# A change to a kernel

A Trainium2 kernel in raw Bass. Each change is traced through the code before it is run; then its result is given, and at the end why.

## The inputs

From the reference program:

~~~python
kernel_name = 'mk_seq_preln_d1_jaxref_r8_f7b0b5'
_drawn_inputs = setup_inputs
def setup_inputs(seed: int=0):
    np.random.seed(seed)
    _w = jnp.asarray
    def _L0_attn_setup():
        import jax, jax.numpy as jnp
        import numpy as np
        import math
        DIM, NHEAD, WINDOW = (128, 16, 128)
        DK = DIM // NHEAD
        key = jax.random.key(seed)
        k1, k2, k3 = jax.random.split(key, 3)
        x = jax.random.normal(k1, (4, 256, DIM), dtype=jnp.float32)
        w_qkv = jax.random.normal(k2, (3 * DIM, DIM), dtype=jnp.float32) * (1.0 / math.sqrt(DIM))
        w_proj = jax.random.normal(k3, (DIM, DIM), dtype=jnp.float32) * (1.0 / math.sqrt(DIM))
        return {'x': x, 'w_qkv': w_qkv, 'w_proj': w_proj}
    _L0_attn_in = _L0_attn_setup()
    def _L0_ffn_setup():
        import jax, jax.numpy as jnp
        import numpy as np
        TOPK = 8
        BN_EPS = 1e-05
        key = jax.random.key(seed)
        ks = jax.random.split(key, 5)
        b, n, d = (2, 128, 128)
        h, nk, kd = (8, 32, 128)
        ne = nk * nk
        scale = 0.02
        return {'inputs': jax.random.normal(ks[0], (b, n, d), jnp.float32), 'gamma': jnp.ones((d,), jnp.float32), 'beta': jnp.zeros((d,), jnp.float32), 'w_q': jax.random.normal(ks[1], (2 * h * kd, d), jnp.float32) * scale, 'keys': jax.random.normal(ks[2], (h, nk, 2, kd), jnp.float32) * scale, 'key_in': jax.random.normal(ks[3], (ne, d), jnp.float32) * scale, 'key_out': jax.random.normal(ks[4], (ne, d), jnp.float32) * scale}
    _L0_ffn_in = _L0_ffn_setup()
    _d = {'L0_attn_x': _L0_attn_in['x'], 'L0_attn_w_qkv': _L0_attn_in['w_qkv'], 'L0_attn_w_proj': _L0_attn_in['w_proj'], 'L0_ffn_gamma': _L0_ffn_in['gamma'], 'L0_ffn_beta': _L0_ffn_in['beta'], 'L0_ffn_w_q': _L0_ffn_in['w_q'], 'L0_ffn_keys': _L0_ffn_in['keys'], 'L0_ffn_key_in': _L0_ffn_in['key_in'], 'L0_ffn_key_out': _L0_ffn_in['key_out']}
    _x0 = _d['L0_attn_x']
    _d['L0_attn_x'] = jax.random.normal(jax.random.fold_in(jax.random.key(seed), 1), (16, 512, 128), dtype=_x0.dtype)
    del _x0
    return _d
def setup_inputs(seed=0):
    import zlib
    import numpy as np
    out = dict(_drawn_inputs(seed))
    spreads = {'L0_ffn_gamma': (1.0, 0.6), 'L0_ffn_beta': (0.0, 0.8)}
    factors = {'L0_ffn_w_q': 8.0, 'L0_ffn_keys': 8.0, 'L0_ffn_key_in': 8.0, 'L0_ffn_key_out': 8.0}
    for name, (base, spread) in spreads.items():
        noise = np.random.default_rng([zlib.crc32(name.encode()), seed]).standard_normal(out[name].shape)
        drawn = base * np.exp(spread * noise) if base else spread * noise
        out[name] = jnp.asarray(drawn.astype(out[name].dtype))
    for name, factor in factors.items():
        out[name] = (out[name] * factor).astype(out[name].dtype)
    return out
~~~

## The kernel

This version passes the check below. Parts that the changes do not touch are left out, as marked.

~~~python
from contextlib import ExitStack
import numpy as np
import concourse.bass as bass
from concourse import mybir
F32 = mybir.dt.float32
BF16 = mybir.dt.bfloat16
ACT = mybir.ActivationFunctionType
ALU = mybir.AluOpType
AX = mybir.AxisListType
P = 128
SEQS = 16
T = 512
TILES = T // P
H = 16
DK = P // H
EPS = 1e-5
TERMS = 9
KQ = TERMS * DK
SHIFT = 3
HT = H // 2 * TILES
TWO_ONES = float(np.array([0x3F803F80], np.uint32).view(np.float32)[0])
SLOT_V = 32
SLOT_PT = 1280
VSLOT = ((6, 1), (10, 1), (14, 1), (2, 2))
ASLOT = (3, 8)
VSUB = TILES * H // 2 * SLOT_V
def attention(nc, ctx, x, w_qkvT, w_projT, identb, band, w_q, keysT, idf, bnst, KM, extra, x1_out, x2T_out, first):
    def sb(name, shape, dt=F32):
        return ctx.enter_context(nc.sbuf_tensor(name, shape, dt))
    def ps(name, shape, dt=F32):
        return ctx.enter_context(nc.psum_tensor(name, shape, dt))
    def sem(name):
        return ctx.enter_context(nc.semaphore(name))
    xs = x.rearrange("(s i p) c -> s p i c", i=TILES, p=P)
    x1s = x1_out.rearrange("(s i p) c -> s p i c", i=TILES, p=P)
    x2Ts = x2T_out.rearrange("c (s n) -> s c n", n=T)
    q_parts = nc.dram_tensor("q_parts", (3, P, T), BF16, kind="Internal").ap()
    k_parts = nc.dram_tensor("k_parts", (3, P, T), BF16, kind="Internal").ap()
    m_parts = nc.dram_tensor("m_parts", (3, H, T), BF16, kind="Internal").ap()
    wq = sb("wq", [P, 3 * P])
    wp = sb("wp", [P, P])
    WQF = sb("WQF", [P, 2 * FH, P])
    KT = sb("KT", [P, 2 * FH * NK])
# ... lines 44 to 58 left out
    Q = [sb(f"Q{b}", [P, H, T], BF16) for b in range(2)]
    K = [sb(f"K{b}", [P, H, T], BF16) for b in range(2)]
    V = [sb(f"V{b}", [P, 2 * VSUB + SLOT_V]) for b in range(2)]
# ... lines 62 to 64 left out
    PT = sb("PT", [P, 8, SLOT_PT])
    U = [sb(f"U{b}", [P, 2, T]) for b in range(2)]
    rec = sb("rec", [P, 2, 2 * H])
    A = sb("A", [P, TILES, P])
    AT = sb("AT", [P, T])
# ... lines 70 to 76 left out
    SX = ps("SX", [P, 2, 256])
    SY = ps("SY", [P, 2, 512])
    TX = ps("TX", [P, 2, 256])
    TY = ps("TY", [P, 2, 512])
    PV = ps("PV", [P, T])
    MB = ps("MB", [P, TILES, P])
# ... lines 83 to 91 left out
    S = {n: sem("a_" + n) for n in names}
    def steps(eng, do):
        for t in (-1, 0, 1):
            do(t, t)
        with eng.Fori(0, 6) as i:
            do(i * 2 + 2, 2)
            do(i * 2 + 3, 3)
        for t in (14, 15, 16, 17):
            do(t, t)
    SHARED = [(1, "mt1", -1, "max_rest", 2, 2), (3, "att0", -2, "att_normed", 2, 1), (4, "xnT", 1, "xnT_ready", 1, 1),
# ... lines 102 to 104 left out
    ORDER = [n for _, n, *_ in SHARED]
    def bank_free(pe, name, t, c):
        at = ORDER.index(name)
        for back in range(1, len(SHARED) + 1):
            j, dt = (at - back) % len(SHARED), -1 if back > at else 0
            _, _, off, sname, per, nth = SHARED[j]
            if 0 <= c + dt + off < SEQS:
                pe.wait_ge(S[sname], (t + dt + off) * per + nth)
                return
    def await_(eng, semaphore, count):
        eng.wait_ge(semaphore, count)
        eng.sem_inc(S["waits_passed"], 1)
    def v_slots(b):
        x = VSUB + SLOT_V // 2
        return V[b][:, 0:2 * x].rearrange("p (s x) -> p s x", s=2)[:, :, 0:VSUB].rearrange("p s (m w) -> p s m w", w=SLOT_V)
# ... lines 120 to 132 left out
        def back(t, half_, b):
            hs = slice(8 * half_, 8 * half_ + 8)
            to = S["heads_0_7_loaded"] if half_ == 0 else S["heads_8_15_loaded"]
            for a in range(3):
                sp.dma_start(K[b][24 * a:24 * a + 24, hs, :],
                             k_parts.rearrange("a (d h) n -> (a d) h n", h=H)[:, hs, :]).then_inc(to, 16)
                for e in range(3):
                    r = 24 * a + 8 * e
                    sp.dma_start(Q[b][r:r + 8, hs, :],
                                 q_parts[a].rearrange("(d h) n -> d h n", h=H)[:, hs, :]).then_inc(to, 16)
        def shift_rows(t, half_, b):
            hs = slice(8 * half_, 8 * half_ + 8)
            sp.dma_start(m_parts[:, hs, :].rearrange("r h (i n) -> (h i) r n", n=P), mp[:, :, :]).then_inc(S["max_parts_stored"], 16)
            await_(sp, S["max_parts_stored"], 16 * (2 * t + half_ + 1))
            sp.dma_start(Q[b][KQ:KQ + 3, hs, :], m_parts[:, hs, :]).then_inc(S["max_rows_loaded"], 16)
# ... lines 148 to 195 left out
    def _(pool):
        nc.gpsimd.memset(half[:, :], -0.5).then_inc(S["v_pads_set"], 1)
        for b in range(2):
            nc.gpsimd.memset(V[b][:, :], 0.0).then_inc(S["v_pads_set"], 1)
        pool.wait_ge(S["v_pads_set"], 3)
        for b in range(2):
            nc.gpsimd.memset(v_slots(b)[:, :, :, DK:DK + 1], 1.0).then_inc(S["v_pads_set"], 1)
        def mask(out, pairs, stop_low):
            s = 1 if stop_low else -1
            return nc.gpsimd.affine_select(out=out, in_=out, compare_op=ALU.is_ge, fill=0.0, base=0,
                                           pattern=([[0, 2]] if pairs else []) + [[s, P]], channel_multiplier=-s)
        def step(t, c):
            for h in range(H):
                if h == 1 and 0 <= c + 1 < SEQS:
                    pool.wait_ge(S["x_variance"], t + 2)
                    nc.gpsimd.tensor_tensor(rs[:, :], ve[:, :], half[:, :], ALU.pow).then_inc(S["x_rstd"], 1)
                if 0 <= c - 1 < SEQS:
                    pt = PT[:, h % 8, :]
                    y = pt[:, 512:1280].rearrange("p (j n) -> p j n", j=2)
                    await_(pool, S["outer_exp"], (t - 1) * H + h + 1)
                    mask(pt[:, 128:256], False, False).then_inc(S["exp_masked"], 1)
                    mask(pt[:, 256:384], False, True).then_inc(S["exp_masked"], 1)
                    await_(pool, S["inner_exp"], (t - 1) * H + h + 1)
                    mask(y[:, :, 0:128], True, True).then_inc(S["exp_masked"], 1)
                    mask(y[:, :, 256:384], True, False).then_inc(S["exp_masked"], 1)
                if h == 13 and 0 <= c - 2 < SEQS:
                    pool.wait_ge(S["x1_variance"], t - 1)
                    nc.gpsimd.tensor_tensor(trs[:, :], te[:, :], half[:, :], ALU.pow).then_inc(S["x1_rstd"], 1)
        steps(pool, step)
    @block.scalar
    def _(act):
        act.wait_ge(S["v_pads_set"], 5)
        def step(t, c):
            b = c % 2
            for h in range(H):
# ... lines 231 to 234 left out
                if h == 4 and 0 <= c + 1 < SEQS:
                    act.wait_ge(S["xn_turned"], t + 2)
                    if c - 1 >= 0:
                        act.wait_ge(S["v_product"], t)
                    nc.scalar.copy(xnT[1 - b][:, :].rearrange("p (i n) -> p i n", n=P), MB[:, :, :]).then_inc(S["xnT_ready"], 1)
                for hh, nm, src, dst, r, sc in ((5, "q", MB, qp, rq, DK ** -0.5), (7, "k", MB, kp, rk, 1.0)):
                    if h == hh and 0 <= c + 1 < SEQS:
# ... lines 242 to 245 left out
                    if h == hh + 1 and 0 <= c + 1 < SEQS:
                        act.wait_ge(S[nm + "_rest"], t + 2)
                        nc.scalar.copy(dst[:, 1, :], r[:, :]).then_inc(S[nm + "_part2"], 1)
                if h == 8 and c == -1:
                    act.wait_ge(S["keys_merged"], 1)
                    nc.scalar.copy(KM[:, :], MB[:, :, :].rearrange("p i n -> p (i n)")).then_inc(S["keys_copied"], 1)
                if h == 13 and 0 <= c < SEQS:
                    act.wait_ge(S["v_product"], t + 1)
                    if c >= 2:
                        act.wait_ge(S["values_product"], (t - 1) * 4)
                    nc.scalar.copy(v_slots(b)[:, :, :, 0:DK], MB[:, :, :].rearrange("p (s i) (m d) -> p s (i m) d", s=2, d=DK)).then_inc(S["v_ready"], 1)
                for g, (sl, ds_) in enumerate(VSLOT):
                    if g % 2 and h == sl and 0 <= c - ds_ < SEQS:
                        act.wait_ge(S["values_product"], (t - ds_) * 4 + g + 1)
                        if c - ds_ >= 2:
                            act.wait_ge(S["att_turned"], (t - ds_ - 1) * 2)
                        nc.scalar.copy(U[(c - ds_) % 2][:, g // 2, :], PV[:, :]).then_inc(S["values_copied"], 1)
                if h == 11 and 0 <= c - 2 < SEQS:
                    act.wait_ge(S["attT_product"], t - 1)
                    nc.scalar.copy(AT[:, :].rearrange("p (i n) -> p i n", n=P), MB[:, :, :]).then_inc(S["attT_copied"], 1)
                if h == 15 and 0 <= c - 2 < SEQS:
                    act.wait_ge(S["x2_turned"], t - 1)
                    if c - 2 >= 1:
                        act.wait_ge(S["x2T_stored"], 16 * (t - 2))
                        act.wait_ge(S["bn_stats_ready"], t - 2)
                    nc.scalar.copy(X2T[:, :].rearrange("p (i n) -> p i n", n=P), MB[:, :, :]).then_inc(S["x2T_ready"], 1)
                if 0 <= c - 1 < SEQS:
                    pt = PT[:, h % 8, :]
# ... lines 274 to 277 left out
                    elif c - 1 >= 1:
                        act.wait_ge(S["values_product"], (t - 2) * 4 + 2 + h // 4 + 1)
                    nc.scalar.activation(pt[:, 0:512], TX[:, :, :].rearrange("p j n -> p (j n)"), ACT.Exp).then_inc(S["outer_exp"], 1)
                    act.wait_ge(S["inner_scoresT"], n)
                    nc.scalar.activation(pt[:, 512:1280].rearrange("p (j n) -> p j n", j=2), TY[:, :, 0:384], ACT.Exp).then_inc(S["inner_exp"], 1)
        def shift(s, nth):
            act.wait_ge(S["maxima_turned"], s * 2 + nth)
            prev = (s * 2 + nth - 1)
            if not isinstance(prev, int) or prev >= 1:
                act.wait_ge(S["max_rows_loaded"], prev * 16)
            nc.scalar.mul(mp[:, 0, :], MB[0:HT, 0, :], -1.0).then_inc(S["max_part1"], 1)
            act.wait_ge(S["max_rest"], s * 2 + nth)
            nc.scalar.copy(mp[:, 1, :], rm[:, :]).then_inc(S["max_part2"], 1)
        steps(act, step)
    @block.vector
    def _(dve):
        def stats(part, s, src, a6, av, ae, s1, s2, to):
            if part == 0:
                for i in range(TILES):
                    nc.vector.bn_stats(a6[:, i, :], src[:, i, :]).then_inc(s1, 1)
                return
            await_(dve, s1, (s + 1) * TILES)
            for i in range(TILES):
                nc.vector.bn_aggr(av[:, i, :], a6[:, i, :]).then_inc(s2, 1)
            dve.wait_ge(s2, (s + 1) * TILES)
            nc.vector.tensor_scalar(ae[:, :], av[:, :, 1], EPS, None, ALU.add).then_inc(to, 1)
        def norm(src, av, r, dst, to):
            for i in range(TILES):
                o = nc.vector.tensor_scalar(dst[:, i, :], src[:, i, :], av[:, i, 0:1], r[:, i:i + 1], ALU.subtract, ALU.mult)
            o.then_inc(to, 1)
        def shift(s, nth):
            dve.wait_ge(S["max_part1"], s * 2 + nth)
            nc.vector.scalar_tensor_tensor(out=rm[:, :], in0=MB[0:HT, 0, :], scalar=-1.0, in1=mp[:, 0, :],
                                           op0=ALU.mult, op1=ALU.subtract).then_inc(S["max_rest"], 1)
            dve.wait_ge(S["max_part2"], s * 2 + nth)
            nc.vector.tensor_tensor(mp[:, 2, :], rm[:, :], mp[:, 1, :], ALU.subtract).then_inc(S["max_part3"], 1)
        def step(t, c):
            b = c % 2
            for h in range(H):
                if 0 <= c < SEQS:
# ... lines 318 to 321 left out
                    if h == 8 and c >= 1:
                        dve.wait_ge(S["maxima_turned"], t * 2)
                    nc.vector.tensor_reduce(mx[:, h, 0:4:3], SX[:, :, :], AX.X, ALU.max).then_inc(S["outer_maxima"], 1)
                    dve.wait_ge(S["inner_scores"], n)
                    nc.vector.tensor_reduce(mx[:, h, 1:3], SY[:, :, 0:384], AX.X, ALU.max).then_inc(S["inner_maxima"], 1)
                if h == 1 and 0 <= c - 1 < SEQS:
                    shift(t - 1, 2)
# ... lines 329 to 343 left out
                for hh, nm, dst, r, sc in ((5, "q", qp, rq, DK ** -0.5), (7, "k", kp, rk, 1.0)):
                    if h == hh and 0 <= c + 1 < SEQS:
                        dve.wait_ge(S[nm + "_part1"], t + 2)
                        nc.vector.scalar_tensor_tensor(out=r[:, :].rearrange("p (i n) -> p i n", n=P), in0=MB[:, :, :], scalar=sc,
                                                       in1=dst[:, 0, :].rearrange("p (i n) -> p i n", n=P),
                                                       op0=ALU.mult, op1=ALU.subtract).then_inc(S[nm + "_rest"], 1)
                    if h == hh + 1 and 0 <= c + 1 < SEQS:
                        dve.wait_ge(S[nm + "_part2"], t + 2)
                        nc.vector.tensor_tensor(dst[:, 2, :], r[:, :], dst[:, 1, :], ALU.subtract).then_inc(S[nm + "_part3"], 1)
                for i, sl in enumerate(ASLOT):
                    if h == sl and 0 <= c - 2 < SEQS:
# ... lines 355 to 359 left out
                        nc.vector.tensor_tensor(A[:, 2 * i:2 * i + 2, :].rearrange("p i (h d) -> p (i h) d", d=DK), hv[:, :, 0:DK],
                                                rec[:, i, :].unsqueeze(2).broadcast_to([P, 2 * H, DK]), ALU.mult).then_inc(S["att_normed"], 1)
                if h == 12 and 0 <= c - 2 < SEQS:
                    dve.wait_ge(S["projected"], t - 1)
                    dve.wait_ge(S["residual_loaded"], 16 * (t - 1))
                    if c - 2 >= 1:
                        dve.wait_ge(S["x1_stored"], 16 * (t - 2))
                    nc.vector.tensor_tensor(X1[:, :, :], MB[:, :, :], xres[:, :, :], ALU.add).then_inc(S["x1_ready"], 1)
                if h == 13 and 0 <= c - 2 < SEQS:
                    dve.wait_ge(S["x1_ready"], t - 1)
# ... lines 370 to 374 left out
            if 0 <= c - 2 < SEQS:
                dve.wait_ge(S["x2T_ready"], t - 1)
                nc.vector.bn_stats(bnst[:, t - 2, :] if isinstance(t, int) else bnst[:, bass.ds(t - 2, 1), :].rearrange("p o n -> p (o n)"), X2T[:, :]).then_inc(S["bn_stats_ready"], 1)
        steps(dve, step)
    @block.tensor
    def _(pe):
        pe.wait_ge(S["consts_loaded"], 80)
        pe.wait_ge(S["v_pads_set"], 5)
        HI, LO = bandb[:, 0:P], bandb[:, P:2 * P]
        def scores(t, c, h):
# ... lines 385 to 387 left out
            if h == 8:
                pe.wait_ge(S["heads_8_15_loaded"], 192 * (t + 1))
            def tile(out, i, k0, k1, clear=True):
                pe.matmul(out, Q[b][0:KQ, h, i * P:(i + 1) * P], K[b][0:KQ, h, k0 * P:k1 * P],
                          start=clear, stop=False, skip_group_check=True)
            def outside(out, band_):
                return pe.matmul(out, idb[:, :], band_, start=False, stop=True, skip_group_check=True)
# ... lines 395 to 406 left out
        def scoresT(t, c, h):
            s = t - 1
            b, n = (c - 1) % 2, s * H + h + 1
            R = KQ + SHIFT
# ... lines 411 to 414 left out
            def tile(out, j, q0, q1):
                return pe.matmul(out[:, 0:(q1 - q0) * P], K[b][0:R, h, j * P:(j + 1) * P], Q[b][0:R, h, q0 * P:q1 * P],
                                 start=True, stop=True, skip_group_check=True)
# ... lines 418 to 425 left out
        SPAN = [(0, 0, 2), (512, 0, 3), (896, 1, 4), (256, 2, 4)]
# ... lines 427 to 440 left out
        def step(t, c):
            b = c % 2
            for h in range(H):
                if 0 <= c < SEQS:
                    scores(t, c, h)
                if h == 1 and 0 <= c - 1 < SEQS:
                    bank_free(pe, "mt1", t, c)
                    pe.wait_ge(S["inner_maxima"], t * H)
                    pe.transpose(MB[0:HT, 0, :], mx[:, 8:16, :].rearrange("p h i -> p (h i)"), idf[:, :]).then_inc(S["maxima_turned"], 1)
                if h == 9 and 0 <= c < SEQS:
                    bank_free(pe, "mt0", t, c)
                    pe.wait_ge(S["inner_maxima"], t * H + 8)
                    pe.transpose(MB[0:HT, 0, :], mx[:, 0:8, :].rearrange("p h i -> p (h i)"), idf[:, :]).then_inc(S["maxima_turned"], 1)
                if h == 4 and 0 <= c + 1 < SEQS:
                    bank_free(pe, "xnT", t, c)
# ... lines 456 to 459 left out
                if h == 5 and 0 <= c + 1 < SEQS:
                    bank_free(pe, "q", t, c)
                    pe.wait_ge(S["xnT_ready"], t + 2)
                    pe.matmul(MB[:, :, :], wq[:, 0:P], xnT[1 - b][:, :], start=True, stop=True).then_inc(S["q_product"], 1)
                if h == 7 and 0 <= c + 1 < SEQS:
                    bank_free(pe, "k", t, c)
                    pe.matmul(MB[:, :, :], wq[:, P:2 * P], xnT[1 - b][:, :], start=True, stop=True).then_inc(S["k_product"], 1)
                if h == 8 and c == -1:
                    pe.wait_ge(S["memory_loaded"], 16 * (2 + len(extra) - 1))
                    pe.wait_ge(S["k_rest"], 1)
                    mb = MB[:, :, :].rearrange("p i n -> p (i n)")
                    for g in range(2 * FH):
                        o = pe.matmul(mb[:, g * NK:(g + 1) * NK], WQF[:, g, :], KT[:, g * NK:(g + 1) * NK], start=True, stop=True)
                    o.then_inc(S["keys_merged"], 1)
                    pe.wait_ge(S["keys_copied"], 1)
                if h == 13 and 0 <= c < SEQS:
                    bank_free(pe, "v", t, c)
                    for i in range(TILES):
                        o = pe.matmul(MB[:, :, :].rearrange("p (s i) n -> p s (i n)", s=2)[:, :, i * P // 2:(i + 1) * P // 2],
# ... lines 479 to 510 left out
GROUPS = 16
GT = 4
GN = GT * P
FH = 8
NK = 32
NE = NK * NK
BLK = NE // P
TOPK = 8
CAND = 20
RING = 16
WRING = 8
BURST = ((), (), (), (), (0, 1, 2, 3, 4, 5), (), (6,), (7,))
EVEN = ((0,), (), (1, 2), (3,), (4, 5), (), (6,), (7,))
SIM0 = 2
SLOT_A, SLOT_OUT, SLOT_SIM, SLOT_B = 0, 2, 4, 6
COPY_B, COPY_A, COPY_OUT, COPY_SIM = 1, 3, 5, 7
def ffn(nc, ctx, x1, x2T, KM, key_in, key_out, gb, ident, bnst, first, out):
    def sb(name, shape, dt=F32):
        return ctx.enter_context(nc.sbuf_tensor(name, shape, dt))
    def ps(name, shape, dt=F32):
        return ctx.enter_context(nc.psum_tensor(name, shape, dt))
    def sem(name):
        return ctx.enter_context(nc.semaphore(name))
# ... lines 534 to 540 left out
    ab = sb("ab", [P, 2])
    X2T = [first[1], sb("X2T1", [P, GN])]
    X1 = [first[0], sb("X11", [P, GT, P])]
    BNT = [sb(f"BNT{b}", [P, GN]) for b in range(2)]
    GE = [sb(f"GE{b}", [P, BLK, GN]) for b in range(2)]
    OUT = [sb(f"OUT{b}", [P, GT, P]) for b in range(2)]
    SIM = [sb(f"SIM{b}", [P, 2, FH, NK]) for b in range(4)]
    M8Y = [sb(f"M8Y{b}", [P, FH, TOPK]) for b in range(2)]
    CD = sb("CD", [P, FH, CAND])
    D8 = sb("D8", [P, FH, TOPK])
    E8 = sb("E8", [P, FH, TOPK])
    Z = sb("Z", [P, FH])
    LZ = sb("LZ", [P, FH])
    NB = [sb(f"NB{b}", [P, FH]) for b in range(2)]
    SUM = [sb(f"SUM{b}", [P, NE]) for b in range(RING)]
    W = [sb(f"W{b}", [P, NE]) for b in range(WRING)]
    CT = [sb(f"CT{b}", [P, BLK, P]) for b in range(2)]
    E = [ps(f"E{b}", [P, NE]) for b in range(2)]
    WT = ps("WT", [P, BLK, P])
    MB = ps("MB2", [P, GN])
    SMALL = ps("SMALL", [P, 4, FH, TOPK])
    M8X = [SMALL[:, b, :, :] for b in range(2)]
    TOP = [SMALL[:, 2 + b, :, :] for b in range(2)]
    names = ("waits_passed half_set bn_mean bn_variance bn_rstd bn_coef x1_loaded x2T_loaded bn_rows "
             "sim_product sim_copied pair_sums exp_ready weights_masked weights_turned "
             "experts_weighted out_product out_copied expert_product expert_copied gelu_ready "
             "out_stored ranked candidates top_ready top_less_max top_exp exp_sum log_sum bias_ready").split()
    S = {n: sem("f_" + n) for n in names}
    def steps(eng, do):
        do(0, 0, True)
        do(1, 1, True)
        with eng.Fori(1, GROUPS // 2 - 1) as i:
            do(i * 2, 0, True)
            do(i * 2 + 1, 1, True)
        do(GROUPS - 2, 0, True)
        do(GROUPS - 1, 1, False)
    def wait_pos(eng, s, v):
        if not isinstance(v, int) or v > 0:
            eng.wait_ge(s, v)
    def await_(eng, semaphore, count):
        eng.wait_ge(semaphore, count)
        eng.sem_inc(S["waits_passed"], 1)
    block = ctx.enter_context(nc.Block())
    @block.sync
    def _(sp):
        sp.sem_inc(S["x2T_loaded"], 16)
        sp.sem_inc(S["x1_loaded"], 16)
        def group(g, b, more):
            real = not (isinstance(g, int) and g == 0)
            if more:
                await_(sp, S["x2T_loaded"], (g + 1) * 16)
                if real:
                    await_(sp, S["bn_rows"], g)
                    await_(sp, S["expert_copied"], g * BLK)
                sp.dma_start(X2T[1 - b][:, :], x2Tg[g + 1]).then_inc(S["x2T_loaded"], 16)
            if real:
                store(g - 1, 1 - b)
            if more:
                await_(sp, S["x1_loaded"], (g + 1) * 16)
                sp.dma_start(X1[1 - b][:, :, :], x1g[g + 1]).then_inc(S["x1_loaded"], 16)
        def store(g, b):
            await_(sp, S["out_copied"], (g + 1) * GT)
            sp.dma_start(outg[g], OUT[b][:, :, :]).then_inc(S["out_stored"], 16)
            await_(sp, S["out_stored"], (g + 1) * 16)
        steps(sp, group)
        store(GROUPS - 1, 1)
    def pair_sums(eng, j, h, q):
        sx = SIM[q][:, 0, h, :].unsqueeze(2).broadcast_to([P, NK, NK])
        sy = SIM[q][:, 1, h, :].unsqueeze(1).broadcast_to([P, NK, NK])
        return eng.tensor_tensor(SUM[(q * FH + h) % RING][:, :].rearrange("p (i j) -> p i j", i=NK), sx, sy, ALU.add)
    def sum_buffer_free(eng, j, h):
        wait_pos(eng, S["weights_masked"], j * FH + h - RING + 1)
    @block.gpsimd
    def _(pool):
        nc.gpsimd.memset(hb[:, :], -0.5).then_inc(S["half_set"], 1)
        pool.wait_ge(S["half_set"], 1)
        pool.wait_ge(S["bn_variance"], 1)
        nc.gpsimd.tensor_tensor(rb[:, :], vb[:, :], hb[:, :], ALU.pow).then_inc(S["bn_rstd"], 1)
        def group(g, b, more):
            for k in range(GT):
                j = g * GT + k
                pool.wait_ge(S["sim_copied"], j + 1)
                for h in range(FH):
                    sum_buffer_free(pool, j, h)
                    pair_sums(nc.gpsimd, j, h, k).then_inc(S["pair_sums"], 1)
        steps(pool, group)
    @block.scalar
    def _(act):
        def sim_copy(j, q):
            act.wait_ge(S["sim_product"], j + 1)
            nc.scalar.copy(SIM[q][:, :, :, :].rearrange("p a h k -> p (a h k)"), MB[:, :]).then_inc(S["sim_copied"], 1)
        def gelus(g, b, half):
            act.wait_ge(S["expert_copied"], g * BLK + (half + 1) * 4)
            o = GE[b][:, 4 * half:4 * half + 4, :].rearrange("p e n -> p (e n)")
            nc.scalar.activation(o, o, ACT.Gelu).then_inc(S["gelu_ready"], 1)
            nc.scalar.preload_act_table_set("natural_log_exp_and_others")
        def o_copy(g, b, e):
            act.wait_ge(S["expert_product"], g * BLK + e + 1)
            nc.scalar.copy(GE[b][:, e, :], MB[:, :]).then_inc(S["expert_copied"], 1)
        def bnt(g, b):
            act.wait_ge(S["x2T_loaded"], (g + 1) * 16)
            nc.scalar.activation(BNT[b][:, :], X2T[b][:, :], ACT.Identity, scale=ab[:, 0:1], bias=ab[:, 1:2]).then_inc(S["bn_rows"], 1)
        def finish(j, g, b, k):
            act.wait_ge(S["out_product"], j + 1)
            wait_pos(act, S["out_stored"], (g - 1) * 16)
            nc.scalar.copy(OUT[b][:, k, :], MB[:, 0:P]).then_inc(S["out_copied"], 1)
        nc.scalar.preload_act_table_set("gelu_and_others")
        for e in range(BLK):
            if e == SIM0:
                sim_copy(0, 0)
            act.wait_ge(S["expert_product"], e + 1)
            nc.scalar.activation(GE[0][:, e, :], E[e // 2 % 2][:, e % 2 * GN:(e % 2 + 1) * GN], ACT.Gelu).then_inc(S["expert_copied"], 1)
        act.wait_ge(S["expert_copied"], BLK)
        act.sem_inc(S["gelu_ready"], 2)
        nc.scalar.preload_act_table_set("natural_log_exp_and_others")
        sim_copy(1, 1)
        sim_copy(2, 2)
        def small_exp(j):
            act.wait_ge(S["top_less_max"], j + 1)
            nc.scalar.activation(E8[:, :, :].rearrange("p h k -> p (h k)"), D8[:, :, :].rearrange("p h k -> p (h k)"), ACT.Exp).then_inc(S["top_exp"], 1)
        def small_ln(j):
            act.wait_ge(S["exp_sum"], j + 1)
            nc.scalar.activation(LZ[:, :], Z[:, :], ACT.Ln).then_inc(S["log_sum"], 1)
        small_exp(0)
        small_ln(0)
        def group(g, b, more):
            for k in range(GT):
                j = g * GT + k
                q = k % 2
                real = not (isinstance(g, int) and g == 0)
                nxt = more or k < GT - 1
                for h in range(FH):
                    if h == 0:
                        act.wait_ge(S["bias_ready"], j + 1)
                    if h == 5 and k == 0 and more:
                        bnt(g + 1, 1 - b)
                    if h == COPY_B and k and more:
                        o_copy(g + 1, 1 - b, 2 * k - 1)
                    if h == COPY_B and not k and real:
                        o_copy(g, b, BLK - 1)
                    if h == COPY_A and more:
                        if k == 0:
                            wait_pos(act, S["experts_weighted"], g * GT)
                        o_copy(g + 1, 1 - b, 2 * k)
                    if h == COPY_OUT and (real or k):
                        finish(j - 1, *((g, b, k - 1) if k else (g - 1, 1 - b, GT - 1)))
                    if h == COPY_SIM and (more or k < 1):
                        sim_copy(j + 3, (k + 3) % 4)
                    act.wait_ge(S["pair_sums"], j * FH + h + 1)
                    wait_pos(act, S["weights_masked"], j * FH + h - 1)
                    nc.scalar.activation(E[h % 2][:, :], SUM[(k * FH + h) % RING][:, :], ACT.Exp, bias=NB[q][:, h:h + 1]).then_inc(S["exp_ready"], 1)
                    if h == 5 and nxt:
                        small_exp(j + 1)
                    if h == 6 and nxt:
                        small_ln(j + 1)
                    if (k, h) == (2, 3) and more:
                        gelus(g + 1, 1 - b, 0)
                    if (k, h) == (0, 3) and real:
                        gelus(g, b, 1)
# ... lines 700 to 702 left out
    def _(dve):
        nc.vector.bn_aggr(mvb[:, :], bnst[:, :, :].rearrange("p s n -> p (s n)")).then_inc(S["bn_mean"], 1)
        dve.wait_ge(S["bn_mean"], 1)
        nc.vector.tensor_scalar(vb[:, :], mvb[:, 1:2], EPS, None, ALU.add).then_inc(S["bn_variance"], 1)
        dve.wait_ge(S["bn_rstd"], 1)
        nc.vector.tensor_tensor(ab[:, 0:1], rb[:, :], gb[:, 0:1], ALU.mult).then_inc(S["bn_coef"], 1)
        dve.wait_ge(S["bn_coef"], 1)
        nc.vector.tensor_tensor(mvb[:, 1:2], mvb[:, 0:1], ab[:, 0:1], ALU.mult).then_inc(S["bn_coef"], 1)
        dve.wait_ge(S["bn_coef"], 2)
        nc.vector.tensor_tensor(ab[:, 1:2], gb[:, 1:2], mvb[:, 1:2], ALU.subtract).then_inc(S["bn_coef"], 1)
        dve.wait_ge(S["bn_coef"], 3)
        def choose(part, j, r, q):
            if part == 0:
                await_(dve, S["sim_copied"], j + 1)
            if part < 4:
                for e in range(4 * part, 4 * part + 4):
                    to = M8X[q] if e < FH else M8Y[q]
                    o = nc.vector.max(to[:, e % FH, :], SIM[r][:, e // FH, e % FH, :])
                if part == 3:
                    o.then_inc(S["ranked"], 1)
            if part == 4:
                dve.wait_ge(S["ranked"], j + 1)
                x, y = M8X[q], M8Y[q]
                nc.vector.tensor_tensor(CD[:, :, 0:8], x[:, :, 0:1].broadcast_to([P, FH, 8]), y[:, :, :], ALU.add)
                nc.vector.tensor_tensor(CD[:, :, 8:12], x[:, :, 1:2].broadcast_to([P, FH, 4]), y[:, :, 0:4], ALU.add)
                nc.vector.tensor_tensor(CD[:, :, 12:16].rearrange("p h (a b) -> p h a b", a=2),
                                        x[:, :, 2:4].unsqueeze(3).broadcast_to([P, FH, 2, 2]),
                                        y[:, :, 0:2].unsqueeze(2).broadcast_to([P, FH, 2, 2]), ALU.add)
                nc.vector.tensor_tensor(CD[:, :, 16:20], x[:, :, 4:8], y[:, :, 0:1].broadcast_to([P, FH, 4]), ALU.add).then_inc(S["candidates"], 1)
            if part == 5:
                await_(dve, S["candidates"], j + 1)
# ... lines 734 to 736 left out
                dve.wait_ge(S["top_ready"], j + 1)
                nc.vector.tensor_tensor(D8[:, :, :], TOP[q][:, :, :], CD[:, :, 0:1].broadcast_to([P, FH, TOPK]), ALU.subtract).then_inc(S["top_less_max"], 1)
            if part == 6:
                dve.wait_ge(S["top_exp"], j + 1)
                nc.vector.tensor_reduce(Z[:, :], E8[:, :, :], AX.X, ALU.add).then_inc(S["exp_sum"], 1)
            if part == 7:
                dve.wait_ge(S["log_sum"], j + 1)
                nc.vector.scalar_tensor_tensor(out=NB[q][:, :], in0=LZ[:, :], scalar=-1.0, in1=TOP[q][:, :, 0], op0=ALU.mult, op1=ALU.subtract).then_inc(S["bias_ready"], 1)
        dve.wait_ge(S["x2T_loaded"], 16)
        nc.vector.tensor_scalar(BNT[0][:, :], X2T[0][:, :], ab[:, 0:1], ab[:, 1:2], ALU.mult, ALU.add).then_inc(S["bn_rows"], 1)
        for part in range(8):
            choose(part, 0, 0, 0)
        def experts(j, g, b, k):
            dve.wait_ge(S["weights_turned"], (j + 1) * FH)
            dve.wait_ge(S["gelu_ready"], (g + 1) * 2)
            wait_pos(dve, S["out_product"], j - 1)
            nc.vector.tensor_tensor(CT[k % 2][:, :, :], WT[:, :, :], GE[b][:, :, k * P:(k + 1) * P], ALU.mult).then_inc(S["experts_weighted"], 1)
        def group(g, b, more):
            for k in range(GT):
                j = g * GT + k
                q = k % 2
                prev = (j - 1, g, b, k - 1) if k else (j - 1, g - 1, 1 - b, GT - 1)
                real = not (isinstance(j, int) and j == 0)
                for h in range(FH):
                    if more or k < GT - 1:
                        for part in (EVEN if k % 2 else BURST)[h]:
                            choose(part, j + 1, (k + 1) % 4, 1 - q)
                    if h == 1 and real:
                        experts(*prev)
                    dve.wait_ge(S["exp_ready"], j * FH + h + 1)
                    wait_pos(dve, S["weights_turned"], j * FH + h - WRING + 1)
                    nc.vector.scalar_tensor_tensor(out=W[h % WRING][:, :], in0=SUM[(k * FH + h) % RING][:, :], scalar=TOP[q][:, h, TOPK - 1:TOPK],
                                                   in1=E[h % 2][:, :], op0=ALU.is_ge, op1=ALU.mult).then_inc(S["weights_masked"], 1)
        steps(dve, group)
        experts(GROUPS * GT - 1, GROUPS - 1, 1, GT - 1)
    @block.tensor
    def _(pe):
        def similar(j, b, k):
            pe.matmul(MB[:, :], BNT[b][:, k * P:(k + 1) * P], KM[:, :], start=True, stop=True).then_inc(S["sim_product"], 1)
        def o_block(b, e):
            pe.matmul(MB[:, :], key_in[:, e * P:(e + 1) * P], X2T[b][:, :], start=True, stop=True).then_inc(S["expert_product"], 1)
        for e in range(BLK):
            if e == SIM0:
                pe.wait_ge(S["bn_rows"], 1)
                similar(0, 0, 0)
            pe.wait_ge(S["x2T_loaded"], 16)
            if e >= 4:
                pe.wait_ge(S["expert_copied"], e - 3)
            pe.matmul(E[e // 2 % 2][:, e % 2 * GN:(e % 2 + 1) * GN], key_in[:, e * P:(e + 1) * P], X2T[0][:, :],
                      start=True, stop=True).then_inc(S["expert_product"], 1)
        for k in (1, 2):
            pe.wait_ge(S["sim_copied"], k)
            similar(k, 0, k)
        def outputs(j, g, b, k):
            po = MB[:, 0:P]
            pe.wait_ge(S["x1_loaded"], (g + 1) * 16)
            pe.matmul(po, ident[:, :], X1[b][:, k, :], start=True, stop=False)
            pe.wait_ge(S["experts_weighted"], j + 1)
            for e in range(BLK):
                o = pe.matmul(po, CT[k % 2][:, e, :], key_out[:, e, :], start=False, stop=(e == BLK - 1))
            o.then_inc(S["out_product"], 1)
        def group(g, b, more):
            for k in range(GT):
                j = g * GT + k
                real = not (isinstance(j, int) and j == 0)
                for h in range(FH):
                    if h == SLOT_A and more:
                        pe.wait_ge(S["x2T_loaded"], (g + 2) * 16)
                        pe.wait_ge(S["sim_copied"], j + 3)
                        pe.wait_ge(S["expert_copied"], (g + 1) * BLK + 2 * k)
                        o_block(1 - b, 2 * k)
                    if h == SLOT_OUT and real:
                        pe.wait_ge(S["sim_copied"], j + 3 if more or k < 2 else GROUPS * GT)
                        pe.wait_ge(S["expert_copied"], (g + 1) * BLK + (2 * k + 1 if more else 0))
                        wait_pos(pe, S["out_copied"], j - 1)
                        outputs(j - 1, *((g, b, k - 1) if k else (g - 1, 1 - b, GT - 1)))
                    if h == SLOT_SIM and (more or k < 1):
                        pe.wait_ge(S["bn_rows"], (g + 1) if k < 1 else (g + 2))
                        pe.wait_ge(S["expert_copied"], (g + 1) * BLK + (2 * k + 1 if more else 0))
                        wait_pos(pe, S["out_copied"], j)
                        similar(j + 3, b if k < 1 else 1 - b, (k + 3) % GT)
                    if h == SLOT_B and more:
                        pe.wait_ge(S["sim_copied"], j + 4)
                        o_block(1 - b, 2 * k + 1)
                    pe.wait_ge(S["weights_masked"], j * FH + h + 1)
                    if h == 0:
                        wait_pos(pe, S["experts_weighted"], j)
                    for e in range(BLK):
                        o = pe.matmul(WT[:, e, :], W[h % WRING][:, e * P:(e + 1) * P], ident[:, :], is_transpose=True,
                                      start=(h == 0 and e % 4 == 0), stop=(h == FH - 1), skip_group_check=True)
                    o.then_inc(S["weights_turned"], 1)
        steps(pe, group)
        pe.wait_ge(S["out_copied"], GROUPS * GT - 1)
        outputs(GROUPS * GT - 1, GROUPS - 1, 1, GT - 1)
def program(nc, x, w_qkvT, w_projT, ident, identb, band, w_q, keysT, key_inT, key_out, gb, out):
    x1 = nc.dram_tensor("x1", (SEQS * T, P), F32, kind="Internal").ap()
    x2T = nc.dram_tensor("x2T", (P, SEQS * T), F32, kind="Internal").ap()
    with ExitStack() as both:
        def sb(name, shape):
            return both.enter_context(nc.sbuf_tensor(name, shape, F32))
        idf = sb("idf", [P, P])
        KI = sb("KI", [P, NE])
        KO = sb("KO", [P, BLK, P])
        KM = sb("KM", [P, 2 * FH * NK])
        GB = sb("GB", [P, 2])
# ... lines 842 to 848 left out
def kernel(L0_attn_x, L0_attn_w_qkv, L0_attn_w_proj, L0_ffn_gamma, L0_ffn_beta, L0_ffn_w_q, L0_ffn_keys,
# ... lines 850 to 874 left out
    args = {name: nc.dram_tensor("in_" + name, a.shape, mybir.dt.from_np(a.dtype), kind="ExternalInput").ap()
            for name, a in arrays.items()}
    out = nc.dram_tensor("out_0", (SEQS * T, P), F32, kind="ExternalOutput").ap()
# ... lines 878 to 881 left out
~~~

## The check

Each version is built for the chip and then run in the instruction-level simulator with its race detector on. The run must end, and the outputs must be finite and agree with the reference within bounds. A version can fail by a data race, a semaphore race, a deadlock, NaN or inf, wrong values, a read of memory that it has not written, or a refusal by the build. The simulator fills memory that was never written with NaN and refuses most reads of bytes that still belong to an earlier tile.

## Change 1, to the kernel above

~~~diff
--- before.py
+++ after.py
@@ -469,7 +469,8 @@
                     pe.wait_ge(S["k_rest"], 1)
                     mb = MB[:, :, :].rearrange("p i n -> p (i n)")
                     for g in range(2 * FH):
-                        o = pe.matmul(mb[:, g * NK:(g + 1) * NK], WQF[:, g, :], KT[:, g * NK:(g + 1) * NK], start=True, stop=True)
+                        at = (g % FH * 2 + g // FH) * NK
+                        o = pe.matmul(mb[:, at:at + NK], WQF[:, g, :], KT[:, g * NK:(g + 1) * NK], start=True, stop=True)
                     o.then_inc(S["keys_merged"], 1)
                     pe.wait_ge(S["keys_copied"], 1)
                 if h == 13 and 0 <= c < SEQS:
@@ -517,7 +518,9 @@
 BLK = NE // P
 TOPK = 8
 CAND = 20
-RING = 16
+PEH = 4
+POOLED = FH - 1
+RING = 2 * POOLED
 WRING = 8
 BURST = ((), (), (), (), (0, 1, 2, 3, 4, 5), (), (6,), (7,))
 EVEN = ((0,), (), (1, 2), (3,), (4, 5), (), (6,), (7,))
@@ -544,7 +547,7 @@
     BNT = [sb(f"BNT{b}", [P, GN]) for b in range(2)]
     GE = [sb(f"GE{b}", [P, BLK, GN]) for b in range(2)]
     OUT = [sb(f"OUT{b}", [P, GT, P]) for b in range(2)]
-    SIM = [sb(f"SIM{b}", [P, 2, FH, NK]) for b in range(4)]
+    SIM = [sb(f"SIM{b}", [P, FH, 2, NK]) for b in range(4)]
     M8Y = [sb(f"M8Y{b}", [P, FH, TOPK]) for b in range(2)]
     CD = sb("CD", [P, FH, CAND])
     D8 = sb("D8", [P, FH, TOPK])
@@ -555,6 +558,8 @@
     SUM = [sb(f"SUM{b}", [P, NE]) for b in range(RING)]
     W = [sb(f"W{b}", [P, NE]) for b in range(WRING)]
     CT = [sb(f"CT{b}", [P, BLK, P]) for b in range(2)]
+    SIMT = [sb(f"SIMT{b}", [2 * NK, P]) for b in range(2)]
+    PAIRS = sb("PAIRS", [2 * NK, NE])
     E = [ps(f"E{b}", [P, NE]) for b in range(2)]
     WT = ps("WT", [P, BLK, P])
     MB = ps("MB2", [P, GN])
@@ -562,7 +567,7 @@
     M8X = [SMALL[:, b, :, :] for b in range(2)]
     TOP = [SMALL[:, 2 + b, :, :] for b in range(2)]
     names = ("waits_passed half_set bn_mean bn_variance bn_rstd bn_coef x1_loaded x2T_loaded bn_rows "
-             "sim_product sim_copied pair_sums exp_ready weights_masked weights_turned "
+             "sim_product pairs_set sim_copied sim_turned simT_copied pair_sums pe_sums exp_ready weights_masked weights_turned "
              "experts_weighted out_product out_copied expert_product expert_copied gelu_ready "
              "out_stored ranked candidates top_ready top_less_max top_exp exp_sum log_sum bias_ready").split()
     S = {n: sem("f_" + n) for n in names}
@@ -604,23 +609,32 @@
             await_(sp, S["out_stored"], (g + 1) * 16)
         steps(sp, group)
         store(GROUPS - 1, 1)
+    def pooled(h):
+        return h if h < PEH else h - 1
+    def sum_of(k, h):
+        return SUM[(k * POOLED + pooled(h)) % RING]
     def pair_sums(eng, j, h, q):
-        sx = SIM[q][:, 0, h, :].unsqueeze(2).broadcast_to([P, NK, NK])
-        sy = SIM[q][:, 1, h, :].unsqueeze(1).broadcast_to([P, NK, NK])
-        return eng.tensor_tensor(SUM[(q * FH + h) % RING][:, :].rearrange("p (i j) -> p i j", i=NK), sx, sy, ALU.add)
+        sx = SIM[q][:, h, 0, :].unsqueeze(2).broadcast_to([P, NK, NK])
+        sy = SIM[q][:, h, 1, :].unsqueeze(1).broadcast_to([P, NK, NK])
+        return eng.tensor_tensor(sum_of(q, h)[:, :].rearrange("p (i j) -> p i j", i=NK), sx, sy, ALU.add)
     def sum_buffer_free(eng, j, h):
-        wait_pos(eng, S["weights_masked"], j * FH + h - RING + 1)
+        wait_pos(eng, S["weights_masked"], (j - 2) * FH + h + 1)
     @block.gpsimd
     def _(pool):
         nc.gpsimd.memset(hb[:, :], -0.5).then_inc(S["half_set"], 1)
         pool.wait_ge(S["half_set"], 1)
         pool.wait_ge(S["bn_variance"], 1)
         nc.gpsimd.tensor_tensor(rb[:, :], vb[:, :], hb[:, :], ALU.pow).then_inc(S["bn_rstd"], 1)
+        xs = ident[0:2 * NK, 0:NK].unsqueeze(2).broadcast_to([2 * NK, NK, NK])
+        ys = ident[0:2 * NK, NK:2 * NK].unsqueeze(1).broadcast_to([2 * NK, NK, NK])
+        nc.gpsimd.tensor_tensor(PAIRS[:, :].rearrange("p (i j) -> p i j", i=NK), xs, ys, ALU.add).then_inc(S["pairs_set"], 1)
         def group(g, b, more):
             for k in range(GT):
                 j = g * GT + k
                 pool.wait_ge(S["sim_copied"], j + 1)
                 for h in range(FH):
+                    if h == PEH:
+                        continue
                     sum_buffer_free(pool, j, h)
                     pair_sums(nc.gpsimd, j, h, k).then_inc(S["pair_sums"], 1)
         steps(pool, group)
@@ -628,7 +642,7 @@
     def _(act):
         def sim_copy(j, q):
             act.wait_ge(S["sim_product"], j + 1)
-            nc.scalar.copy(SIM[q][:, :, :, :].rearrange("p a h k -> p (a h k)"), MB[:, :]).then_inc(S["sim_copied"], 1)
+            nc.scalar.copy(SIM[q][:, :, :, :].rearrange("p h a k -> p (h a k)"), MB[:, :]).then_inc(S["sim_copied"], 1)
         def gelus(g, b, half):
             act.wait_ge(S["expert_copied"], g * BLK + (half + 1) * 4)
             o = GE[b][:, 4 * half:4 * half + 4, :].rearrange("p e n -> p (e n)")
@@ -640,6 +654,10 @@
         def bnt(g, b):
             act.wait_ge(S["x2T_loaded"], (g + 1) * 16)
             nc.scalar.activation(BNT[b][:, :], X2T[b][:, :], ACT.Identity, scale=ab[:, 0:1], bias=ab[:, 1:2]).then_inc(S["bn_rows"], 1)
+        def simT_copy(j, k):
+            act.wait_ge(S["sim_turned"], j + 1)
+            wait_pos(act, S["pe_sums"], j - 1)
+            nc.scalar.copy(SIMT[k % 2][:, :], MB[0:2 * NK, P:2 * P]).then_inc(S["simT_copied"], 1)
         def finish(j, g, b, k):
             act.wait_ge(S["out_product"], j + 1)
             wait_pos(act, S["out_stored"], (g - 1) * 16)
@@ -655,6 +673,7 @@
         nc.scalar.preload_act_table_set("natural_log_exp_and_others")
         sim_copy(1, 1)
         sim_copy(2, 2)
+        simT_copy(0, 0)
         def small_exp(j):
             act.wait_ge(S["top_less_max"], j + 1)
             nc.scalar.activation(E8[:, :, :].rearrange("p h k -> p (h k)"), D8[:, :, :].rearrange("p h k -> p (h k)"), ACT.Exp).then_inc(S["top_exp"], 1)
@@ -682,13 +701,20 @@
                         if k == 0:
                             wait_pos(act, S["experts_weighted"], g * GT)
                         o_copy(g + 1, 1 - b, 2 * k)
+                    if h == COPY_OUT and nxt:
+                        simT_copy(j + 1, k + 1)
                     if h == COPY_OUT and (real or k):
                         finish(j - 1, *((g, b, k - 1) if k else (g - 1, 1 - b, GT - 1)))
                     if h == COPY_SIM and (more or k < 1):
                         sim_copy(j + 3, (k + 3) % 4)
-                    act.wait_ge(S["pair_sums"], j * FH + h + 1)
-                    wait_pos(act, S["weights_masked"], j * FH + h - 1)
-                    nc.scalar.activation(E[h % 2][:, :], SUM[(k * FH + h) % RING][:, :], ACT.Exp, bias=NB[q][:, h:h + 1]).then_inc(S["exp_ready"], 1)
+                    if h == PEH:
+                        act.wait_ge(S["pe_sums"], j + 1)
+                        wait_pos(act, S["weights_turned"], j * FH + h - WRING + 1)
+                        nc.scalar.activation(W[h % WRING][:, :], E[h % 2][:, :], ACT.Exp, bias=NB[q][:, h:h + 1]).then_inc(S["exp_ready"], 1)
+                    else:
+                        act.wait_ge(S["pair_sums"], j * POOLED + pooled(h) + 1)
+                        wait_pos(act, S["weights_masked"], j * FH + h - 1)
+                        nc.scalar.activation(E[h % 2][:, :], sum_of(k, h)[:, :], ACT.Exp, bias=NB[q][:, h:h + 1]).then_inc(S["exp_ready"], 1)
                     if h == 5 and nxt:
                         small_exp(j + 1)
                     if h == 6 and nxt:
@@ -717,7 +743,7 @@
             if part < 4:
                 for e in range(4 * part, 4 * part + 4):
                     to = M8X[q] if e < FH else M8Y[q]
-                    o = nc.vector.max(to[:, e % FH, :], SIM[r][:, e // FH, e % FH, :])
+                    o = nc.vector.max(to[:, e % FH, :], SIM[r][:, e % FH, e // FH, :])
                 if part == 3:
                     o.then_inc(S["ranked"], 1)
             if part == 4:
@@ -765,8 +791,9 @@
                         experts(*prev)
                     dve.wait_ge(S["exp_ready"], j * FH + h + 1)
                     wait_pos(dve, S["weights_turned"], j * FH + h - WRING + 1)
-                    nc.vector.scalar_tensor_tensor(out=W[h % WRING][:, :], in0=SUM[(k * FH + h) % RING][:, :], scalar=TOP[q][:, h, TOPK - 1:TOPK],
-                                                   in1=E[h % 2][:, :], op0=ALU.is_ge, op1=ALU.mult).then_inc(S["weights_masked"], 1)
+                    sums, exps = (E[h % 2], W[h % WRING]) if h == PEH else (sum_of(k, h), E[h % 2])
+                    nc.vector.scalar_tensor_tensor(out=W[h % WRING][:, :], in0=sums[:, :], scalar=TOP[q][:, h, TOPK - 1:TOPK],
+                                                   in1=exps[:, :], op0=ALU.is_ge, op1=ALU.mult).then_inc(S["weights_masked"], 1)
         steps(dve, group)
         experts(GROUPS * GT - 1, GROUPS - 1, 1, GT - 1)
     @block.tensor
@@ -784,9 +811,20 @@
                 pe.wait_ge(S["expert_copied"], e - 3)
             pe.matmul(E[e // 2 % 2][:, e % 2 * GN:(e % 2 + 1) * GN], key_in[:, e * P:(e + 1) * P], X2T[0][:, :],
                       start=True, stop=True).then_inc(S["expert_product"], 1)
+        def turn_sims(j, k):
+            pe.matmul(MB[:, P:2 * P], SIM[k % 4][:, PEH:PEH + 2, :, :].rearrange("p h a k -> p (h a k)"), ident[:, :],
+                      is_transpose=True, start=True, stop=True).then_inc(S["sim_turned"], 1)
+        def pe_sums(j, k):
+            for u in range(2):
+                o = pe.matmul(E[PEH % 2][:, u * GN:(u + 1) * GN], SIMT[k % 2][:, :], PAIRS[:, u * GN:(u + 1) * GN], start=True, stop=True)
+            o.then_inc(S["pe_sums"], 1)
         for k in (1, 2):
             pe.wait_ge(S["sim_copied"], k)
             similar(k, 0, k)
+        pe.wait_ge(S["sim_copied"], 3)
+        turn_sims(0, 0)
+        pe.wait_ge(S["pairs_set"], 1)
+        pe.wait_ge(S["simT_copied"], 1)
         def outputs(j, g, b, k):
             po = MB[:, 0:P]
             pe.wait_ge(S["x1_loaded"], (g + 1) * 16)
@@ -805,20 +843,28 @@
                         pe.wait_ge(S["sim_copied"], j + 3)
                         pe.wait_ge(S["expert_copied"], (g + 1) * BLK + 2 * k)
                         o_block(1 - b, 2 * k)
-                    if h == SLOT_OUT and real:
+                    if h == SLOT_OUT:
                         pe.wait_ge(S["sim_copied"], j + 3 if more or k < 2 else GROUPS * GT)
                         pe.wait_ge(S["expert_copied"], (g + 1) * BLK + (2 * k + 1 if more else 0))
                         wait_pos(pe, S["out_copied"], j - 1)
+                        pe.wait_ge(S["simT_copied"], j + 1)
+                    if h == SLOT_OUT and (more or k < GT - 1):
+                        turn_sims(j + 1, k + 1)
+                    if h == SLOT_OUT and real:
                         outputs(j - 1, *((g, b, k - 1) if k else (g - 1, 1 - b, GT - 1)))
                     if h == SLOT_SIM and (more or k < 1):
                         pe.wait_ge(S["bn_rows"], (g + 1) if k < 1 else (g + 2))
                         pe.wait_ge(S["expert_copied"], (g + 1) * BLK + (2 * k + 1 if more else 0))
                         wait_pos(pe, S["out_copied"], j)
+                        pe.wait_ge(S["simT_copied"], j + 2)
                         similar(j + 3, b if k < 1 else 1 - b, (k + 3) % GT)
                     if h == SLOT_B and more:
                         pe.wait_ge(S["sim_copied"], j + 4)
                         o_block(1 - b, 2 * k + 1)
                     pe.wait_ge(S["weights_masked"], j * FH + h + 1)
+                    if h == PEH - 2:
+                        pe.wait_ge(S["simT_copied"], j + 1)
+                        pe_sums(j, k)
                     if h == 0:
                         wait_pos(pe, S["experts_weighted"], j)
                     for e in range(BLK):
~~~

### Trace

1. The diff, hunk by hunk.
- Attention `keys_merged`: matmul g writes columns `at` instead of `g * NK`, so the KM column order changes.
- Constants: `PEH = 4`, `POOLED = 7`, `RING = 14`.
- SIM becomes `[P, FH, 2, NK]`. New SBUF: SIMT0/1 `[64, P]` and PAIRS `[64, NE]`.
- New semaphores: pairs_set, sim_turned, simT_copied, pe_sums.
- `pooled`, `sum_of`, `pair_sums`, `sum_buffer_free`: the SUM slot rule.
- Pool builds PAIRS and skips head 4.
- ACT: a new sim_copy view, `simT_copy`, and head 4 exp from E[0] into W[4].
- DVE: the max view, and head 4 masking with E[0] as sums and W[4] as exps.
- PE: `turn_sims` into MB columns 128:256, `pe_sums` into E[0], new waits, and SLOT_OUT waits also at j=0.

2. Column order. Index g = a*8+h goes to (h*2+a)*32. For g=0, 1, 8, 15 this gives 0, 64, 32, 480, a permutation of 16 disjoint slots. SIM as (h a k) reads the same order, since the old view (a h k) had g = a*8+h. `choose` reads `[e % FH, e // FH]`, and `pair_sums` reads h,0 and h,1. All agree. Every matmul there has start=True and accumulates nothing, so clearing the bank's bits is harmless.

3. Space. SUM shrinks by two 4 KiB buffers (8192 bytes). SIMT adds 1024 and PAIRS 4096, so SBUF falls by 3072. PSUM is E 4 banks, WT 2, MB 1, SMALL 1: 8 banks, unchanged.

4. SUM ring. The slot is (k*7+pooled) % 14, and 4*7=28 is a multiple of 14, so j and j-2 share slots across groups. Pool waits `(j - 2) * FH + h + 1`: j=0 and j=1 give at most 0 and are skipped; j=2,h=0 waits 1; j=8,h=7 waits 56, the mask of j=6,h=7. ACT's read precedes that mask through exp_ready. ACT waits `j * POOLED + pooled(h) + 1`: j=1,h=5 gives 12, which is pool's twelfth increment (7+5). j=63,h=7 gives 448 = 64*7. The counts close.

5. Arithmetic of head 4. `turn_sims` transposes SIM[:, 4:6], 128 columns; partitions 0..63 hold head 4, a=0 then a=1. PAIRS[p,(i,j)] = ident[p,i] + ident[p,32+j], so SIMT.T @ PAIRS gives x[i]+y[j]. Could `is_ge` against TOP lose the eighth entry by rounding? One term is x*1, one y*1, and the rest are zeros, so an fp32 accumulation rounds once, like the Vector add. The Trainium skill gives fp32 accumulation but not how fp32 products are formed in the array, so a small doubt remains.

6. Operands. `pe_sums` contracts 64 partitions with N=512, and each output half fills one bank of E[0]. The mask has in0 E[0] in PSUM and in1 W[4] in SBUF. The scalar TOP lies in PSUM, but the Trainium skill's PSUM page says pointer scalars do not count towards the one PSUM tensor input. Out equals in1 at the same addresses, element by element. Pool touches only SBUF. All legal.

7. First reads of new buffers. PAIRS: PE waits `pairs_set` 1 before the loop. Its source `ident` comes from the left-out program lines; PE waits `consts_loaded` in attention before its transposes use `idf`. The handover to pool rests on the boundary between the two blocks, whose lines are left out. SIMT0: written by `simT_copy(0, 0)`, and PE waits simT_copied 1.
Prologue chain: sim_copy(2) makes sim_copied 3, then turn_sims(0), then simT_copy(0), then PE proceeds. PE's pairs_set wait needs only pool, which needs bn_variance from DVE. No cycle.

8. E[0]. PE at h=2 waits `weights_masked` 8j+3, so mask 2, the last reader, is finished; that also covers ACT's write for head 2. ACT head 4 waits pe_sums j+1, then reads E[0]. DVE mask 4 follows exp_ready 8j+5. ACT head 6 rewrites E[0] after weights_masked 8j+5, which is mask 4. Heads 3 and 5 use E[1]. Closed.

9. W[4]. ACT now writes it. Its wait `j * FH + h - WRING + 1` is 8j-3, meaning head 4 of j-1 is turned: j=1 waits 5, correct. At j=0 it is skipped and there is no earlier user.

10. Bank MB holds two things at once: `outputs` writes columns 0:128 right after `turn_sims` wrote 128:256, and ACT reads partitions 0..63 of the latter. Disjoint columns still collide per bank × quadrant. Can `simT_copy(j+1)` run during outputs(j-1)? It waits only for sim_turned j+2. But it sits at ACT h=5, after head 4 waited `pe_sums` j+1. PE issues pe_sums(j) after outputs(j-1), and matmuls complete in program order. The outputs are therefore complete, and no collision is possible.

11. The next writers of MB. SLOT_SIM waits out_copied j and `simT_copied` j+2, covering both ACT reads. SLOT_B and the next SLOT_A follow similar, with their sim_copied waits. In the last group for k>=1 there is no similar; the next writer is SLOT_OUT, where `simT_copied` is at least (j+1)+1. At j=63 it waits 64, and copies 0..63 give 64. The final outputs waits out_copied 63. Before `turn_sims`, the expert_copied, sim_copied and out_copied waits empty the bank.

12. Is a cycle added at j=0? PE h=2 now waits expert_copied 9. ACT gives it at h=3 through `o_copy(1, 1, 0)`, whose product PE issued at SLOT_A. ACT's head 2 needs pair_sums 3 and weights_masked 1. PE h=4 waits simT_copied 2; ACT h=5 gives it after head 4, which needs only PE's h=2 work. DVE's burst at h=4 needs sim_copied j+2, already present. The middle trips have the same shape. In the last group turn_sims and simT_copy share the condition k<3.

13. Reuse. SIMT[k%2]: simT_copy(j+1) waits pe_sums j, so pe_sums(j-1), the older user of that slot, is done; k+1=4 maps to slot 0, as the next k=0 reads. SIM slot of j-1 is overwritten by sim_copy(j+3), whose product PE issues long after turn_sims(j-1). Pool's last read of j-1 is covered by ACT's pair_sums wait at h=6 (7j+6). Each new semaphore has one incrementing engine and rising counts.

14. Weighing. No printed line shows a fault. The riskiest access is ACT's read of MB beside `outputs` in one bank, closed by `act.wait_ge(S["pe_sums"], j + 1)` at head 4. The remaining doubt is exact equality of the fp32 sums with the threshold. The forecast is a pass.

Verdict before the run: it passes the check (chance of passing: 86 in 100).

### Result

The version passed the check. It also gave the right result on a Trainium2 chip.

## Why change 1 passed

A near version was refused by the build:

~~~text
AssertionError: matmul: the stationary operand (lhsT) lowers to [[512, 128], [256, 2], [1, 32]], which must be a [K, M] pattern with exactly one free dimension (got 3 dims including the partition dim); slice or rearrange lhsT so its free dims merge (the compiler back end: "RHS AP can only have one free dimension")
  line 891, in program: ffn(nc, ctx, x1, x2T, KM, KI, KO, GB, idf, bnst, first, out)
  line 794, in ffn: @block.tensor
  line 824, in _: turn_sims(0, 0)
  line 810, in turn_sims: pe.matmul(MB[0:2 * NK, P:2 * P], SIM[k % 4][:, :, PEH, :], ident[:, :], is_transpose=True, start=True, stop=True).then_inc(S["sim_turned"], 1)
~~~

From that version to this one (the hunks that bear on the fault; 4 others are left out):

~~~diff
--- before.py
+++ after.py
@@ -470,5 +470,6 @@
                     mb = MB[:, :, :].rearrange("p i n -> p (i n)")
                     for g in range(2 * FH):
-                        o = pe.matmul(mb[:, g * NK:(g + 1) * NK], WQF[:, g, :], KT[:, g * NK:(g + 1) * NK], start=True, stop=True)
+                        at = (g % FH * 2 + g // FH) * NK
+                        o = pe.matmul(mb[:, at:at + NK], WQF[:, g, :], KT[:, g * NK:(g + 1) * NK], start=True, stop=True)
                     o.then_inc(S["keys_merged"], 1)
                     pe.wait_ge(S["keys_copied"], 1)
@@ -547,5 +548,5 @@
     GE = [sb(f"GE{b}", [P, BLK, GN]) for b in range(2)]
     OUT = [sb(f"OUT{b}", [P, GT, P]) for b in range(2)]
-    SIM = [sb(f"SIM{b}", [P, 2, FH, NK]) for b in range(4)]
+    SIM = [sb(f"SIM{b}", [P, FH, 2, NK]) for b in range(4)]
     M8Y = [sb(f"M8Y{b}", [P, FH, TOPK]) for b in range(2)]
     CD = sb("CD", [P, FH, CAND])
@@ -613,6 +615,6 @@
         return SUM[(k * POOLED + pooled(h)) % RING]
     def pair_sums(eng, j, h, q):
-        sx = SIM[q][:, 0, h, :].unsqueeze(2).broadcast_to([P, NK, NK])
-        sy = SIM[q][:, 1, h, :].unsqueeze(1).broadcast_to([P, NK, NK])
+        sx = SIM[q][:, h, 0, :].unsqueeze(2).broadcast_to([P, NK, NK])
+        sy = SIM[q][:, h, 1, :].unsqueeze(1).broadcast_to([P, NK, NK])
         return eng.tensor_tensor(sum_of(q, h)[:, :].rearrange("p (i j) -> p i j", i=NK), sx, sy, ALU.add)
     def sum_buffer_free(eng, j, h):
@@ -638,5 +643,5 @@
         def sim_copy(j, q):
             act.wait_ge(S["sim_product"], j + 1)
-            nc.scalar.copy(SIM[q][:, :, :, :].rearrange("p a h k -> p (a h k)"), MB[:, :]).then_inc(S["sim_copied"], 1)
+            nc.scalar.copy(SIM[q][:, :, :, :].rearrange("p h a k -> p (h a k)"), MB[:, :]).then_inc(S["sim_copied"], 1)
         def gelus(g, b, half):
             act.wait_ge(S["expert_copied"], g * BLK + (half + 1) * 4)
@@ -739,5 +744,5 @@
                 for e in range(4 * part, 4 * part + 4):
                     to = M8X[q] if e < FH else M8Y[q]
-                    o = nc.vector.max(to[:, e % FH, :], SIM[r][:, e // FH, e % FH, :])
+                    o = nc.vector.max(to[:, e % FH, :], SIM[r][:, e % FH, e // FH, :])
                 if part == 3:
                     o.then_inc(S["ranked"], 1)
@@ -808,13 +813,9 @@
                       start=True, stop=True).then_inc(S["expert_product"], 1)
         def turn_sims(j, k):
-            pe.matmul(MB[0:2 * NK, P:2 * P], SIM[k % 4][:, :, PEH, :], ident[:, :], is_transpose=True, start=True, stop=True).then_inc(S["sim_turned"], 1)
+            pe.matmul(MB[:, P:2 * P], SIM[k % 4][:, PEH:PEH + 2, :, :].rearrange("p h a k -> p (h a k)"), ident[:, :],
+                      is_transpose=True, start=True, stop=True).then_inc(S["sim_turned"], 1)
         def pe_sums(j, k):
-            rows = SIMT[k % 2][:, :]
             for u in range(2):
-                to = E[PEH % 2][:, u * GN:(u + 1) * GN].rearrange("p (i n) -> p i n", n=NK)
-                xs = ident[0:2 * NK, u * NK // 2:(u + 1) * NK // 2].unsqueeze(2).broadcast_to([2 * NK, NK // 2, NK])
-                ys = ident[0:2 * NK, NK:2 * NK].unsqueeze(1).broadcast_to([2 * NK, NK // 2, NK])
-                pe.matmul(to, rows, xs, is_transpose=True, start=True, stop=False, skip_group_check=True)
-                o = pe.matmul(to, rows, ys, is_transpose=True, start=False, stop=True, skip_group_check=True)
+                o = pe.matmul(E[PEH % 2][:, u * GN:(u + 1) * GN], SIMT[k % 2][:, :], PAIRS[:, u * GN:(u + 1) * GN], start=True, stop=True)
             o.then_inc(S["pe_sums"], 1)
         for k in (1, 2):
~~~

The layout of SIM is where it could most easily have broken. The message states the rule: the stationary operand must be a [K, M] pattern with exactly one free dimension. The near version kept `[P, 2, FH, NK]` and passed `SIM[k % 4][:, :, PEH, :]`, whose two halves of 32 stand 256 elements apart: `[[512, 128], [256, 2], [1, 32]]`, so nothing merges. With `[P, FH, 2, NK]`, `SIM[k % 4][:, PEH:PEH + 2, :, :].rearrange("p h a k -> p (h a k)")` is 128 adjacent columns, elements 256 to 383, and merges into one free dimension.

The new layout holds only because the merged keys follow it: `at = (g % FH * 2 + g // FH) * NK` puts g=8 (head 0, second half) at column 32, and `pair_sums` and `choose` index head first. The copy reads 64 rows, head 4 only; head 5's rows stay in PSUM unread.

The near version also formed the sums with two transposes, `start=True` then `start=False`. That build stopped before it, so its effect is not run; the PSUM page says only that 1- and 2-byte transposes never accumulate. This version uses an ordinary product with PAIRS.

In MB, `act.wait_ge(S["pe_sums"], j + 1)` keeps the ACT copy behind `outputs`.

The trace in hindsight. The forecast was right. Step 6 carries the build side, but it checks the contraction, banks and PSUM inputs and never the free dimensions of lhsT; the merge itself is only implied by step 5's "128 columns". Steps 2, 4, 8, 10 and 12 close the order and the waits, and their counts recount correctly: 8j+3, 8j+5, expert_copied 9, 448. Step 10 says that `simT_copy(j+1)` waits only for sim_turned j+2; it also waits for pe_sums j, as step 13 says, but that count does not cover outputs(j-1), so the step's conclusion still needs the head 4 wait. Step 13 says that a wait for pe_sums j covers the older user of the slot: `wait_pos(act, S["pe_sums"], j - 1)`, called for j+1, waits for j, and that count includes pe_sums(j-1), so it holds. Step 7 rests on left-out program lines for `ident`. The result settles the doubt of step 5 about fp32 rounding against the threshold, within the check's bounds and in the chip run.

To carry over. When a slice of an existing SBUF tile becomes a matmul's stationary operand, work out its strides and check that the free dimensions merge into one; if the layout is changed for that, check every producer and reader of the tile for the same order.
